# Attention-half schedule: interleaved Haar terms on ScalarE and GpSimd, and split divide and second-norm statistics on VectorE

A Trainium2 kernel in raw Bass, reviewed for correctness before it was run.

## The reference

~~~python
import numpy as np
import jax
import jax.numpy as jnp
def _softmax(x, axis=-1):
    return jax.nn.softmax(x, axis=axis)
def _gelu(x):
    return jax.nn.gelu(x, approximate=True)
def _silu(x):
    return jax.nn.silu(x)
def _sigmoid(x):
    return jax.nn.sigmoid(x)
def _layernorm(x, axis=-1, eps=1e-05):
    m = jnp.mean(x, axis=axis, keepdims=True)
    v = jnp.var(x, axis=axis, keepdims=True)
    return (x - m) / jnp.sqrt(v + eps)
def _scatter_add(tgt, idx, src, axis=0):
    return tgt.at[idx].add(src)
def _segment_sum(src, seg, n):
    return jax.ops.segment_sum(src, seg, n)
kernel_name = 'mk_audio_tower_d1_tok_audfeat1024_r4_caaf2e'
def setup_inputs(seed: int=0):
    np.random.seed(seed)
    _w = jnp.asarray
    def _rec_inputs():
        import jax
        import jax.numpy as jnp
        _rk = jax.random.key(seed)
        x = -0.000154596 + 0.999967 * jax.random.normal(jax.random.fold_in(_rk, 1), (64, 256, 64), jnp.float32)
        return x
    x = _rec_inputs()
    def _L0_tok_setup():
        import jax, jax.numpy as jnp
        import numpy as np
        BS, NX, CN = (32, 4096, 64)
        key = jax.random.key(seed)
        k1, k2 = jax.random.split(key)
        x = jax.random.normal(k1, (BS, NX, CN), dtype=jnp.float32)
        haar_ker = jax.random.normal(k2, (4, 4), dtype=jnp.float32)
        return {'x': x, 'haar_ker': haar_ker}
    _L0_tok_all = _L0_tok_setup()
    _L0_tok_in = {k: v for k, v in _L0_tok_all.items() if k in ('haar_ker',)}
    del _L0_tok_all
    def _L0_attn_setup():
        import math
        import jax, jax.numpy as jnp
        import numpy as np
        EMBED_DIM = 256
        NUM_HEADS = 16
        HEAD_DIM = EMBED_DIM // NUM_HEADS
        def _xavier(key, fan_in, fan_out):
            lim = math.sqrt(6.0 / (fan_in + fan_out))
            return jax.random.uniform(key, (fan_out, fan_in), jnp.float32, -lim, lim)
        key = jax.random.key(seed)
        kx, kq, kk, kv, ko = jax.random.split(key, 5)
        B, L = (4, 512)
        x = jax.random.normal(kx, (B, L, EMBED_DIM), jnp.float32)
        return {'x': x, 'wq': _xavier(kq, EMBED_DIM, EMBED_DIM), 'bq': jnp.zeros((EMBED_DIM,), jnp.float32), 'wk': _xavier(kk, EMBED_DIM, EMBED_DIM), 'bk': jnp.zeros((EMBED_DIM,), jnp.float32), 'wv': _xavier(kv, EMBED_DIM, EMBED_DIM), 'bv': jnp.zeros((EMBED_DIM,), jnp.float32), 'wo': _xavier(ko, EMBED_DIM, EMBED_DIM), 'bo': jnp.zeros((EMBED_DIM,), jnp.float32)}
    _L0_attn_all = _L0_attn_setup()
    _L0_attn_in = {k: v for k, v in _L0_attn_all.items() if k in ('wq', 'bq', 'wk', 'bk', 'wv', 'bv', 'wo', 'bo')}
    del _L0_attn_all
    def _L0_ffn_setup():
        import jax, jax.numpy as jnp
        import numpy as np
        BLOCK = 32
        W_BITS = 4
        ACT_BITS = 16
        def act_qdq(x):
            qmax = 2.0 ** (ACT_BITS - 1) - 1.0
            scale = jnp.maximum(jnp.max(jnp.abs(x)) / qmax, 1e-12)
            return jnp.clip(jnp.round(x / scale), -qmax - 1.0, qmax) * scale
        def fixed_qdq_u16(x):
            scale = 1.0 / 65536.0
            return jnp.clip(jnp.round(x / scale), 0.0, 65535.0) * scale
        def lpbq_dequant(w):
            O, I = w.shape
            qmax = 2.0 ** (W_BITS - 1) - 1.0
            wb = w.reshape(O, I // BLOCK, BLOCK)
            s = jnp.maximum(jnp.max(jnp.abs(wb), axis=-1, keepdims=True) / qmax, 1e-12)
            wq = jnp.clip(jnp.round(wb / s), -qmax - 1.0, qmax) * s
            return wq.reshape(O, I)
        key = jax.random.key(seed)
        k1, k2, k3, k4 = jax.random.split(key, 4)
        B, S, H, I = (2, 1024, 256, 768)
        x = jax.random.normal(k1, (B, S, H), jnp.float32)
        w_gate = jax.random.normal(k2, (I, H), jnp.float32) * 0.02
        w_up = jax.random.normal(k3, (I, H), jnp.float32) * 0.02
        w_down = jax.random.normal(k4, (H, I), jnp.float32) * 0.02
        return {'x': x, 'w_gate': w_gate, 'w_up': w_up, 'w_down': w_down}
    _L0_ffn_all = _L0_ffn_setup()
    _L0_ffn_in = {k: v for k, v in _L0_ffn_all.items() if k in ('w_gate', 'w_up', 'w_down')}
    del _L0_ffn_all
    return {'x': x, 'L0_tok_haar_ker': _L0_tok_in['haar_ker'], 'L0_attn_wq': _L0_attn_in['wq'], 'L0_attn_bq': _L0_attn_in['bq'], 'L0_attn_wk': _L0_attn_in['wk'], 'L0_attn_bk': _L0_attn_in['bk'], 'L0_attn_wv': _L0_attn_in['wv'], 'L0_attn_bv': _L0_attn_in['bv'], 'L0_attn_wo': _L0_attn_in['wo'], 'L0_attn_bo': _L0_attn_in['bo'], 'L0_ffn_w_gate': _L0_ffn_in['w_gate'], 'L0_ffn_w_up': _L0_ffn_in['w_up'], 'L0_ffn_w_down': _L0_ffn_in['w_down']}
def reference(x, L0_tok_haar_ker, L0_attn_wq, L0_attn_bq, L0_attn_wk, L0_attn_bk, L0_attn_wv, L0_attn_bv, L0_attn_wo, L0_attn_bo, L0_ffn_w_gate, L0_ffn_w_up, L0_ffn_w_down):
    import jax
    import jax.numpy as jnp
    def _L0_tok_ref(x, haar_ker):
        import jax, jax.numpy as jnp
        import numpy as np
        BS, NX, CN = (32, 4096, 64)
        bs, nx, cn = x.shape
        cl = nx // 4
        xb = jnp.transpose(x, (0, 2, 1)).reshape(bs, cn, cl, 4)
        r = jnp.einsum('bclj,kj->blkc', xb, haar_ker)
        return r.reshape(bs, cl, 4 * cn)
    def _L0_attn_ref(x, wq, bq, wk, bk, wv, bv, wo, bo):
        import math
        import jax, jax.numpy as jnp
        import numpy as np
        EMBED_DIM = 256
        NUM_HEADS = 16
        HEAD_DIM = EMBED_DIM // NUM_HEADS
        def _xavier(key, fan_in, fan_out):
            lim = math.sqrt(6.0 / (fan_in + fan_out))
            return jax.random.uniform(key, (fan_out, fan_in), jnp.float32, -lim, lim)
        B, L, D = x.shape
        H, Dh = (NUM_HEADS, HEAD_DIM)
        def proj(w, b):
            return (jnp.einsum('bld,ed->ble', x, w) + b).reshape(B, L, H, Dh).transpose(0, 2, 1, 3)
        q, k, v = (proj(wq, bq), proj(wk, bk), proj(wv, bv))
        scale = 1.0 / math.sqrt(H)
        scores = jnp.einsum('bhqd,bhkd->bhqk', q, k) * scale
        attn = jax.nn.softmax(scores, axis=-1)
        out = jnp.einsum('bhqk,bhkd->bhqd', attn, v)
        out = out.transpose(0, 2, 1, 3).reshape(B, L, D)
        return jnp.einsum('bld,ed->ble', out, wo) + bo
    def _L0_ffn_ref(x, w_gate, w_up, w_down):
        import jax, jax.numpy as jnp
        import numpy as np
        BLOCK = 32
        W_BITS = 4
        ACT_BITS = 16
        def act_qdq(x):
            qmax = 2.0 ** (ACT_BITS - 1) - 1.0
            scale = jnp.maximum(jnp.max(jnp.abs(x)) / qmax, 1e-12)
            return jnp.clip(jnp.round(x / scale), -qmax - 1.0, qmax) * scale
        def fixed_qdq_u16(x):
            scale = 1.0 / 65536.0
            return jnp.clip(jnp.round(x / scale), 0.0, 65535.0) * scale
        def lpbq_dequant(w):
            O, I = w.shape
            qmax = 2.0 ** (W_BITS - 1) - 1.0
            wb = w.reshape(O, I // BLOCK, BLOCK)
            s = jnp.maximum(jnp.max(jnp.abs(wb), axis=-1, keepdims=True) / qmax, 1e-12)
            wq = jnp.clip(jnp.round(wb / s), -qmax - 1.0, qmax) * s
            return wq.reshape(O, I)
        x = act_qdq(x)
        up = act_qdq(x @ lpbq_dequant(w_up).T)
        gate = act_qdq(x @ lpbq_dequant(w_gate).T)
        sig = fixed_qdq_u16(jax.nn.sigmoid(gate))
        gate = act_qdq(gate * sig)
        o = act_qdq(gate * up)
        return o @ lpbq_dequant(w_down).T
    h = _L0_tok_ref(x, L0_tok_haar_ker)
    h = h + _L0_attn_ref(_layernorm(h, axis=-1), L0_attn_wq, L0_attn_bq, L0_attn_wk, L0_attn_bk, L0_attn_wv, L0_attn_bv, L0_attn_wo, L0_attn_bo)
    h = h + _L0_ffn_ref(_layernorm(h, axis=-1), L0_ffn_w_gate, L0_ffn_w_up, L0_ffn_w_down)
    return h
_drawn_inputs = setup_inputs
def setup_inputs(seed=0):
    import zlib
    import numpy as np
    out = dict(_drawn_inputs(seed))
    spreads = {'L0_attn_bq': (0.0, 0.8),
     'L0_attn_bk': (0.0, 0.8),
     'L0_attn_bv': (0.0, 0.1),
     'L0_attn_bo': (0.0, 0.1)}
    factors = {'L0_ffn_w_gate': 4.677, 'L0_ffn_w_up': 4.629, 'L0_ffn_w_down': 4.631}
    for name, (base, spread) in spreads.items():
        noise = np.random.default_rng([zlib.crc32(name.encode()), seed]).standard_normal(out[name].shape)
        drawn = base * np.exp(spread * noise) if base else spread * noise
        out[name] = jnp.asarray(drawn.astype(out[name].dtype))
    for name, factor in factors.items():
        out[name] = (out[name] * factor).astype(out[name].dtype)
    return out
~~~

## The kernel before

This version passed the check below.

Parts that the change does not touch are left out, as marked.

~~~python
from contextlib import ExitStack
import concourse.bass as bass
from concourse import mybir
F32 = mybir.dt.float32
F16 = mybir.dt.float16
I16 = mybir.dt.int16
U16 = mybir.dt.uint16
I32 = mybir.dt.int32
U32 = mybir.dt.uint32
ALU = mybir.AluOpType
ACT = mybir.ActivationFunctionType
AX = mybir.AxisListType
P = 128
B, L, D = 64, 64, 256
T = B * L
H, DH = 16, 16
KT = D // P
FI = 768
MT = FI // P
NT = 4
GT = NT * P
G = T // GT
HB = P // DH
HP = H // 2
VW = 2 * (DH + 1)
BLOCK = 32
WTOP = 512.0
XTOP = 256.0
QTOP = 16.0
QMAX = 32767.0
TERMS_AT = ((0, 1), (2, 3), (), ())
ACT_FIRST, ACT_LAST = ((0, 1), (0, 1), (0, 1), (0,)), ((), (), (), (1,))
DVE_FIRST, DVE_LAST = ((0, 1), (), (), (0,)), ((), (0, 1), (0, 1), (1,))
BANKS = 4
NTERM = 3
PARTS = ((0, 0), (0, 1), (1, 0))
EPS = 1e-5
TINY = 1e-12
def linear(f, it):
    if isinstance(it, int):
        return f(it)
    a, b = f(1), f(2)
    return it * (b - a) + (2 * a - b) if b != a else a
def wait(eng, sem, f, it, plain=None):
    v = linear(f, it)
    if not isinstance(v, int):
# ... lines 47 to 85 left out
def attend(nc, t, w):
    order, number = bank_plan()
    with ExitStack() as ctx:
        sb = lambda name, shape, dt: ctx.enter_context(nc.sbuf_tensor(name, shape, dt))
        sem = lambda name: ctx.enter_context(nc.semaphore(name))
# ... lines 91 to 116 left out
        scores = ctx.enter_context(nc.psum_tensor("scores", [P, H * L], F32))
        turn_p = [ctx.enter_context(nc.psum_tensor(f"turn_p{i}", [P, 4, P], F32)) for i in range(2)]
        general = [ctx.enter_context(nc.psum_tensor(f"general{i}", [P, 512], F32)) for i in range(BANKS)]
        NW = MT * D
# ... lines 121 to 124 left out
        NB = NW // BLOCK
# ... lines 126 to 176 left out
        bo_set = sem("bo_set")
        def power_ps(first):
            return general[1] if first == 0 else turn_bank[3]
        def group(gs):
            return lambda it: 2 * it + gs
        carrier = sem("carrier")
        def use_of(kind, gs, n):
            if kind in ("turn", "proj", "vals"):
                return lambda i: (kind, 2 * i + gs, n)
            return lambda i: (kind, 8 * i + 4 * gs + n, 0)
        def bank(kind, gs, n, it):
            found = {number[use_of(kind, gs, n)(i)] % BANKS for i in ([it] if isinstance(it, int) else range(1, G // 2 - 1))}
            assert len(found) == 1
# ... lines 190 to 192 left out
        def run(engine, step):
# ... lines 194 to 200 left out
            for gs in range(2):
                for p in range(NT):
                    step(G // 2 - 1, gs, p)
        def last(it, gs, ahead):
            return isinstance(it, int) and 2 * it + gs + ahead >= G
        def tile(gs, p):
            return lambda it: 8 * it + 4 * gs + p
        def prior(it, gs, p, back):
            u = 4 * gs + p - back
            if isinstance(it, int) and 8 * it + u < 0:
# ... lines 211 to 213 left out
        def _(sp):
            def load_x(it, gs):
                g = group(gs)
                wait(sp, term_done, lambda i: 16 * (g(i) - 1), it, plain=carrier)
                sp.dma_start(xin[gs % 2][:], x_rows[:, bass.ds(linear(lambda i: NT * g(i), it), NT), :]).then_inc(x_in[gs % 2], 16)
            def spread_keys(it, gs):
                g = group(gs)
                wait(sp, lo_qk, lambda i: 4 * g(i) + 2, it)
                wait(sp, hi_qk, lambda i: 4 * g(i) + 2, it, plain=carrier)
                wait(sp, scored, lambda i: 4 * (g(i) - 1), it)
                for hh in range(HB):
# ... lines 225 to 240 left out
        @block.gpsimd
        def _(pool):
            def rstd_of(it, gs):
                g = group(gs)
                s = gs % 2
                wait(pool, aggr_done, lambda i: 4 * (g(i) + 1), it, plain=carrier)
                wait(pool, xn_done, lambda i: 4 * (g(i) - 1), it, plain=carrier)
                nc.gpsimd.tensor_scalar(rstd[s][:], mean_var[s][:, :, 1], 1.0, EPS, ALU.mult, ALU.add).then_inc(rstd_op, 1)
                wait(pool, rstd_op, lambda i: 3 * g(i) + 1, it, plain=carrier)
                nc.gpsimd.tensor_tensor(rstd[s][:], rstd[s][:], w["neghalf"][:], ALU.pow).then_inc(rstd_op, 1)
                wait(pool, rstd_op, lambda i: 3 * g(i) + 2, it, plain=carrier)
                nc.gpsimd.tensor_scalar(rstd[s][:], rstd[s][:], XTOP, 1.0, ALU.mult, ALU.mult).then_inc(rstd_op, 1)
            def add_terms(it, gs, k):
                g = group(gs)
                h = hres[:, bass.ds(linear(lambda i: NT * g(i), it), NT), k * 64:(k + 1) * 64]
                for j in range(1, 4):
                    wait(pool, term_done, lambda i: 16 * g(i) + 4 * k + j + 1, it)
                    wait(pool, haar_op, lambda i: 12 * g(i) + 3 * k + j - 1, it, plain=carrier)
                    nc.gpsimd.tensor_tensor(h, h, term[(3 * k + j - 1) % NTERM][:], ALU.add).then_inc(haar_op, 1)
            def add_bias(it, gs):
                g = group(gs)
                wait(pool, xn_done, lambda i: 4 * (g(i) + 1), it, plain=carrier)
                for p in range(NT):
                    h = hres[:, bass.ds(linear(lambda i: NT * g(i) + p, it), 1), :].rearrange("p a d -> p (a d)")
                    nc.gpsimd.tensor_tensor(h, h, w["bo"][:], ALU.add).then_inc(hb_done, 1)
            def rstd2_of(it, gs):
                g = group(gs)
                wait(pool, aggr2_done, lambda i: 4 * (g(i) + 1), it, plain=carrier)
                wait(pool, rstd2_op, lambda i: 2 * g(i), it, plain=carrier)
                nc.gpsimd.tensor_scalar(var2[:], mean_var_b[gs % 2][:, :, 1], 1.0, EPS, ALU.mult, ALU.add).then_inc(rstd2_op, 1)
                wait(pool, rstd2_op, lambda i: 2 * g(i) + 1, it, plain=carrier)
                nc.gpsimd.tensor_tensor(w["rstd2"][:, bass.ds(linear(lambda i: NT * g(i), it), NT)], var2[:],
                                        w["neghalf"][:], ALU.pow).then_inc(rstd2_op, 1)
            def split(it, gs, n):
                g = group(gs)
                dst = (kT, qT)[n // 2][gs % 2]
                wait(pool, raw_done, lambda i: 4 * g(i) + n + 1, it, plain=carrier)
                if n == 0:
                    wait(pool, diag_in[gs % 2], lambda i: 16 * HB * (g(i) // 2), it, plain=carrier)
                if n == 2:
                    wait(pool, scored, lambda i: 4 * (g(i) - 1), it, plain=carrier)
                nc.gpsimd.tensor_scalar(dst[:, 0, n % 2, :], raw[:, n % 2, :], 1.0, 1.0, ALU.mult, ALU.mult).then_inc(hi_qk, 1)
                wait(pool, hi_qk, lambda i: 4 * g(i) + n + 1, it, plain=carrier)
                nc.gpsimd.tensor_tensor(dst[:, 1, n % 2, :], raw[:, n % 2, :], dst[:, 0, n % 2, :], ALU.subtract).then_inc(lo_qk, 1)
            nc.gpsimd.memset(w["ident"][:], 0.0).then_inc(const, 1)
            nc.gpsimd.memset(ones, 1.0).then_inc(const, 1)
            nc.gpsimd.memset(w["neghalf"][:], -0.5).then_inc(const, 1)
            pool.wait_ge(const, 1)
            nc.gpsimd.affine_select(out=w["ident"][:], in_=w["ident"][:], compare_op=ALU.not_equal, fill=1.0, base=0,
                                    pattern=[[-1, P]], channel_multiplier=1).then_inc(const, 1)
            pool.wait_ge(const, 4)
            for gs in range(2):
                for k in range(4):
                    add_terms(0, gs, k)
                rstd_of(0, gs)
                if gs == 0:
                    nc.gpsimd.memset(kdiag[0].bitcast(U32), 0).then_inc(zeroed, 1)
                    pool.wait_ge(bo_set, 1)
                add_bias(0, gs)
                if gs == 0:
                    for n in range(4):
                        split(0, 0, n)
            pool.wait_ge(turned_w, len(turns))
            nc.gpsimd.memset(kdiag[1].bitcast(U32), 0).then_inc(zeroed, 1)
            def step(it, gs, p):
                if not last(it, gs, 1) and p in (1, 2):
                    split(it, gs + 1, 2 * p - 2)
                    split(it, gs + 1, 2 * p - 1)
                if not last(it, gs, 2):
                    for k in TERMS_AT[p]:
                        add_terms(it, gs + 2, k)
                if not last(it, gs, 2) and p == 2:
                    rstd_of(it, gs + 2)
                if not last(it, gs, 2) and p == 3:
                    add_bias(it, gs + 2)
                if p == 1 and prior(it, gs, 0, 1):
                    rstd2_of(it, gs - 1)
            run(pool, step)
            rstd2_of(G // 2 - 1, 1)
        @block.scalar
        def _(act):
            def make_terms(it, gs, k):
                g, s = group(gs), gs % 2
                wait(act, x_in[s], lambda i: 16 * (g(i) // 2 + 1), it)
                for j in range(4):
                    src, c = xin[s][:, :, j * 64:(j + 1) * 64], w["haar"][:, 4 * k + j:4 * k + j + 1]
                    if j == 0:
                        dst = hres[:, bass.ds(linear(lambda i: NT * g(i), it), NT), k * 64:(k + 1) * 64]
                    else:
                        wait(act, haar_op, lambda i: 12 * g(i) + 3 * k + j - NTERM, it)
                        dst = term[(3 * k + j - 1) % NTERM][:]
                    nc.scalar.activation(dst, src, ACT.Copy, scale=c).then_inc(term_done, 1)
            def chunk(it, gs, c, halves=(0, 1)):
                g, s = group(gs), gs % 2
                for half in halves:
                    n = 2 * c + half
                    use = (("turn", "proj", "proj", "vals")[c], n)
                    src = general[bank(use[0], gs, n, it)]
                    wait(act, full, lambda i: number[(use[0], g(i), n)] + 1, it)
                    if c == 0:
                        if half == 0:
                            wait(act, full, lambda i: number[("vals", g(i) - 1, 7)] + 1 if g(i) >= 1 else 0, it)
                        nc.scalar.activation(xnT[:, 0, half, :], src[:], ACT.Copy).then_inc(hi_x, 1)
                    elif c in (1, 2):
# ... lines 345 to 349 left out
                    else:
                        v = src[:].rearrange("p (t q h d) -> p t q h d", t=2, q=HP, h=2)
                        if half == 0:
                            wait(act, full, lambda i: number[("pv", 4 * g(i) - 5, 0)] + 1 if g(i) >= 2 else 0, it)
                            act.wait_ge(ones_set, 6)
                        for hh in range(2):
# ... lines 356 to 359 left out
            def turn_prob(it, gs, p):
                u = tile(gs, p)
                s = p % 2
                for j in range(2):
                    wait(act, turned_p, lambda i: 2 * u(i) + j + 1, it)
                    wait(act, full, lambda i: number[("pv", u(i) - 2, 0)] + 1 if u(i) >= 2 else 0, it)
                    nc.scalar.activation(probT[s][:, 4 * j:4 * j + 4, :], turn_p[j][:], ACT.Copy).then_inc(probT_done, 1)
            def turn_att(it, gs, p):
# ... lines 368 to 370 left out
                wait(act, full, lambda i: number[("turn_o", u(i), 0)] + 1, it)
                wait(act, full, lambda i: number[("out", u(i) - 2, 0)] + 1 if u(i) >= 2 else 0, it)
                for kt in range(KT):
                    nc.scalar.activation(attT[s][:, kt, :], general[bk][:, kt * P:(kt + 1) * P], ACT.Identity,
                                         bias=w["bias"][:, 4 + kt:5 + kt], scale=w["value_scale"][:, 0:1]).then_inc(attT_done, 1)
            def exp(it, gs, p):
                u = tile(gs, p)
                wait(act, shifted, lambda i: u(i) + 1, it)
                nc.scalar.activation(prob[p % 2][:], prob[p % 2][:], ACT.Exp, scale=w["score_scale"][:, 0:1]).then_inc(exp_done, 1)
            def high_parts(todo, first):
                for n, (srcs, dst, (kt, cols), col) in enumerate(todo, first):
                    src = turn_bank[n % 4][:, 0:P * len(srcs)]
                    act.wait_ge(turned_w, n + 1)
                    if dst is w["o"]:
                        nc.scalar.activation(dst[:, kt, cols], src, ACT.Copy).then_inc(hi_w, 1)
                    else:
                        nc.scalar.activation(dst[0][:, kt, cols], src, ACT.Identity, scale=w["wtop"][:, col:col + 1]).then_inc(hi_w, 1)
            act.dma_start(rows_in[0:1, 16:], t["bo"].rearrange("(a d) -> a d", a=1)).then_inc(small_in[1], 16)
            for j, name in enumerate(("bq", "bk", "bv")):
                act.dma_start(bias_rows[2 * j:2 * j + 2, :], t[name].rearrange("(a p) -> a p", p=P)).then_inc(small_in[1], 16)
            for j, name in enumerate(("w_gate", "w_up")):
                act.dma_start(ffn_nat[j], t[name].rearrange("(a p) i -> p a i", p=P)).then_inc(ffn_in[j], 16)
            act.dma_start(ffn_nat[2], t["w_down"].rearrange("(a p) i -> p a i", p=P)).then_inc(ffn_in[2], 16)
            act.wait_ge(powers_of, 1)
            for k in range(4):
                make_terms(0, 0, k)
            act.wait_ge(scaled, 1)
            high_parts(attn_turns, 0)
            for c in range(4):
                chunk(0, 0, c)
            for k in range(4):
                make_terms(0, 1, k)
            act.wait_ge(scaled, 2)
            high_parts(ffn_turns, len(attn_turns))
            def step(it, gs, p):
                if (q := prior(it, gs, p, 1)):
                    turn_prob(it, *q)
                if (q := prior(it, gs, p, 2)):
                    turn_att(it, *q)
                if not last(it, gs, 1):
                    chunk(it, gs + 1, p, ACT_FIRST[p])
                exp(it, gs, p)
                if not last(it, gs, 1):
                    chunk(it, gs + 1, p, ACT_LAST[p])
                if not last(it, gs, 2):
                    for k in TERMS_AT[p]:
                        make_terms(it, gs + 2, k)
            run(act, step)
            turn_prob(G // 2 - 1, 1, 3)
            turn_att(G // 2 - 1, 1, 2)
            turn_att(G // 2 - 1, 1, 3)
        @block.vector
        def _(dve):
            for i in range(2):
                nc.vector.memset(vals[i][:], 0.0).then_inc(ones_set, 1)
            dve.wait_ge(ones_set, 2)
            for i in range(2):
                nc.vector.memset(vals[i][0:L, :, :, DH:DH + 1], 1.0).then_inc(ones_set, 1)
                nc.vector.memset(vals[i][L:P, :, :, VW - 1:VW], 1.0).then_inc(ones_set, 1)
            done = [0]
            def small(ins):
                done[0] += 1
                ins.then_inc(vec, 1)
                dve.wait_ge(vec, done[0])
            def powers(first, shown):
                dve.wait_ge(small_ps, shown)
                small(nc.vector.tensor_reduce(top[:, 0:1], power_ps(first)[0:3, 0:P], AX.X, ALU.max))
# ... lines 438 to 447 left out
            def quantise_weights(j):
# ... lines 449 to 458 left out
                dve.sem_inc(ffn_ready, 1)
            def low_parts(todo, first):
                for n, (srcs, dst, (kt, cols), col) in enumerate(todo, first):
                    if dst is not w["o"]:
# ... lines 463 to 487 left out
            def norm_stats(it, gs):
                g, s = group(gs), gs % 2
                dve.wait_ge(haar_op, linear(lambda i: 12 * g(i) + 12, it))
                wait(dve, aggr_done, lambda i: 4 * g(i), it, plain=carrier)
                for p in range(NT):
                    h = hres[:, bass.ds(linear(lambda i: NT * g(i) + p, it), 1), :].rearrange("p a d -> p (a d)")
                    nc.vector.bn_stats(stats[:, p, :], h).then_inc(stats_done, 1)
                wait(dve, xn_done, lambda i: 4 * (g(i) - 1), it)
                for p in range(NT):
                    wait(dve, stats_done, lambda i: 4 * g(i) + p + 1, it, plain=carrier)
                    nc.vector.bn_aggr(mean_var[s][:, p, :], stats[:, p, :]).then_inc(aggr_done, 1)
            def normalise(it, gs):
                g, s = group(gs), gs % 2
                wait(dve, rstd_op, lambda i: 3 * (g(i) + 1), it)
                wait(dve, full, lambda i: number[("turn", g(i) - 1, 1)] + 1 if g(i) >= 1 else 0, it)
                for p in range(NT):
                    h = hres[:, bass.ds(linear(lambda i: NT * g(i) + p, it), 1), :].rearrange("p a d -> p (a d)")
                    nc.vector.tensor_scalar(xn[:, p, :], h, mean_var[s][:, p, 0:1], rstd[s][:, p:p + 1],
                                            ALU.subtract, ALU.mult).then_inc(xn_done, 1)
            def chunk(it, gs, c, halves=(0, 1)):
                g, s = group(gs), gs % 2
                for half in halves:
                    n = 2 * c + half
                    if c == 0:
                        bk = bank("turn", gs, n, it)
                        wait(dve, full, lambda i: number[("turn", g(i), n)] + 1, it)
                        wait(dve, hi_x, lambda i: 2 * g(i) + half + 1, it)
                        nc.vector.tensor_tensor(xnT[:, 1, half, :], general[bk][:], xnT[:, 0, half, :],
                                                ALU.subtract).then_inc(lo_x, 1)
                    elif c in (1, 2):
                        continue
                    else:
                        bk = bank("vals", gs, n, it)
                        v = general[bk][:].rearrange("p (t q h d) -> p t q h d", t=2, q=HP, h=2)
                        wait(dve, full, lambda i: number[("vals", g(i), n)] + 1, it)
                        if half == 0:
                            wait(dve, full, lambda i: number[("pv", 4 * g(i) - 5, 0)] + 1 if g(i) >= 2 else 0, it)
                        for hh in range(2):
                            cols = slice(hh * (DH + 1), hh * (DH + 1) + DH)
                            dst = vals[s][L * hh:L * hh + L, :, :, cols].rearrange("p (t b) q d -> p t b q d", b=2)
                            nc.vector.tensor_copy(dst[:, 2 * half:2 * half + 2, 1],
                                                  v[L:P, :, :, hh, :]).then_inc(vals_dve, 1)
            def shift(it, gs, p):
                u, s = tile(gs, p), p % 2
                wait(dve, scored, lambda i: u(i) + 1, it)
                sc = scores[:].rearrange("p (h k) -> p h k", k=L)
                nc.vector.tensor_reduce(rowmax[s][:], sc, AX.X, ALU.max).then_inc(max_done, 1)
                wait(dve, max_done, lambda i: u(i) + 1, it)
                wait(dve, turned_p, lambda i: 2 * (u(i) - 1), it)
                nc.vector.tensor_tensor(prob[s][:].rearrange("p (h k) -> p h k", k=L), sc,
                                        rowmax[s][:].unsqueeze(2).broadcast_to([P, H, L]), ALU.subtract).then_inc(shifted, 1)
            def divide(it, gs, p):
                u, s = tile(gs, p), p % 2
                bk = bank("pv", gs, p, it)
                pv = general[bk][:, 0:HP * VW].rearrange("p (h c) -> p h c", c=DH + 1)
                wait(dve, full, lambda i: number[("pv", u(i), 0)] + 1, it)
                nc.vector.reciprocal(rden[s][:], pv[:, :, DH]).then_inc(rden_done, 1)
                wait(dve, rden_done, lambda i: u(i) + 1, it)
                wait(dve, full, lambda i: number[("turn_o", u(i) - 2, 0)] + 1 if u(i) >= 2 else 0, it)
                nc.vector.tensor_tensor(att[s][:].rearrange("p (h d) -> p h d", d=DH), pv[:, :, 0:DH],
                                        rden[s][:].unsqueeze(2).broadcast_to([P, H, DH]), ALU.mult).then_inc(att_done, 1)
            def residual(it, gs, p):
                u, s = tile(gs, p), p % 2
                bk = bank("out", gs, p, it)
                h = hres[:, bass.ds(linear(lambda i: u(i), it), 1), :].rearrange("p a d -> p (a d)")
                wait(dve, full, lambda i: number[("out", u(i), 0)] + 1, it)
                wait(dve, hb_done, lambda i: u(i) + 1, it)
                nc.vector.tensor_tensor(h, general[bk][:, 0:D], h, ALU.add).then_inc(h_done, 1)
                wait(dve, aggr2_done, lambda i: u(i) - 1, it)
                wait(dve, h_done, lambda i: u(i) + 1, it, plain=carrier)
                nc.vector.bn_stats(stats2[s][:], h).then_inc(stats2_done, 1)
                if p == 0:
                    wait(dve, kept2, lambda i: u(i) // 4 - 1, it)
                    wait(dve, rstd2_op, lambda i: 2 * (u(i) // 4 - 1), it)
                wait(dve, stats2_done, lambda i: u(i) + 1, it, plain=carrier)
                nc.vector.bn_aggr(mean_var_b[gs % 2][:, p, :], stats2[s][:]).then_inc(aggr2_done, 1)
            def largest(it, gs):
                g = group(gs)
                wait(dve, rstd2_op, lambda i: 2 * (g(i) + 1), it)
                nc.vector.tensor_copy(w["mean2"][:, bass.ds(linear(lambda i: NT * g(i), it), NT)],
                                      mean_var_b[gs % 2][:, :, 0]).then_inc(kept2, 1)
                wait(dve, kept2, lambda i: g(i) + 1, it)
                for half in range(2):
                    wait(dve, max2_done, lambda i: 2 * g(i) + half + 1, it)
                    for p in range(2):
                        n = linear(lambda i: NT * g(i) + 2 * half + p, it)
                        h = hres[:, bass.ds(n, 1), :].rearrange("p a d -> p (a d)")
                        nc.vector.tensor_scalar(xn2[:, p, :], h, w["mean2"][:, bass.ds(n, 1)],
                                                w["rstd2"][:, bass.ds(n, 1)], ALU.subtract, ALU.mult).then_inc(xn2_done, 1)
                    wait(dve, xn2_done, lambda i: 4 * g(i) + 2 * half + 2, it)
                    nc.vector.tensor_reduce(w["xmax"][:, bass.ds(linear(lambda i: 2 * g(i) + half, it), 1)], xn2[:], AX.XY,
# ... lines 579 to 593 left out
            norm_stats(0, 1)
            normalise(0, 1)
            low_parts(ffn_turns, len(attn_turns))
            dve.sem_inc(max2_done, 1)
            def step(it, gs, p):
                shift(it, gs, p)
                if not last(it, gs, 1):
                    chunk(it, gs + 1, p, DVE_FIRST[p])
                if (q := prior(it, gs, p, 1)):
                    divide(it, *q)
                if p == 3 and not last(it, gs, 2):
                    normalise(it, gs + 2)
                if not last(it, gs, 1):
                    chunk(it, gs + 1, p, DVE_LAST[p])
                if (q := prior(it, gs, p, 2)):
                    residual(it, *q)
                if p == 2 and not last(it, gs, 2):
                    norm_stats(it, gs + 2)
                if p == 1 and prior(it, gs, 1, 8):
                    largest(it, gs - 2)
                if p == 3 and last(it, gs, 1):
                    largest(it, 0)
            run(dve, step)
            divide(G // 2 - 1, 1, 3)
            residual(G // 2 - 1, 1, 2)
            residual(G // 2 - 1, 1, 3)
            largest(G // 2 - 1, 1)
        @block.tensor
        def _(pe):
            def begin(kind, gs, n, it):
                readers = {"turn": lambda g, n: ((hi_x, 2 * g + n + 1), (lo_x, 2 * g + n + 1)),
                           "proj": lambda g, n: ((raw_done, 4 * g + n - 1),),
                           "vals": lambda g, n: ((vals_act, 4 * g + 2 * n - 10), (vals_dve, 4 * g + 2 * n - 10)),
                           "pv": lambda u, _: ((att_done, u + 1),),
                           "turn_o": lambda u, _: ((attT_done, 2 * u + 2),),
                           "out": lambda u, _: ((h_done, u + 1),)}
                def former(i):
                    at = number[use_of(kind, gs, n)(i)] - BANKS
# ... lines 632 to 711 left out
            def project(it, gs, p):
# ... lines 713 to 717 left out
                done.then_inc(full, 1)
            def show_powers(first):
                pe.wait_ge(peaks_w, first // 3 + 1)
                nc.tensor.transpose(power_ps(first)[0:3, 0:P], colmax[:, first:first + 3], w["ident"][:]).then_inc(small_ps, 1)
                pe.wait_ge(powers_of, first // 3 + 2)
                nc.tensor.matmul(power_ps(first)[:, P:P + 6], ones, diag, start=True, stop=True).then_inc(small_ps, 1)
            def turn_weights(todo, first):
                for n, (srcs, _, _, _) in enumerate(todo, first):
                    if n >= 4:
                        pe.wait_ge(hi_w, n - 3)
                        pe.wait_ge(lo_w, sum(1 for g in turns[:n - 3] if g[1] is not w["o"]))
                    for i, src in enumerate(srcs):
                        last = nc.tensor.transpose(turn_bank[n % 4][:, i * P:(i + 1) * P], src, w["ident"][:])
                    last.then_inc(turned_w, 1)
            pe.wait_ge(const, 4)
            pe.wait_ge(small_in[0], 16)
            nc.tensor.matmul(general[0][:, 0:16], ones[0:1, :], rows_in[:, 0:16], start=True, stop=True).then_inc(small_ps, 1)
            pe.wait_ge(small_in[1], 64)
            nc.tensor.matmul(general[2][:, 0:D], ones[0:1, :], rows_in[:, 16:], start=True, stop=True).then_inc(small_ps, 1)
            nc.tensor.transpose(general[3][:, 0:6], bias_rows, w["ident"][0:6, 0:6]).then_inc(small_ps, 1)
            show_powers(0)
            pe.wait_ge(attn_in, 64)
            turn_weights(attn_turns, 0)
            pe.wait_ge(hi_w, len(attn_turns))
            pe.wait_ge(lo_w, len(attn_turns) - KT)
            for c in range(4):
                chunk(0, 0, c)
# ... lines 745 to 747 left out
            turn_weights(ffn_turns, len(attn_turns))
            pe.wait_ge(hi_w, len(turns))
            pe.wait_ge(lo_w, len(turns) - KT)
            def step(it, gs, p):
                score(it, gs, p)
# ... lines 753 to 770 left out
def build(nc, t, out):
    with ExitStack() as ctx:
        sb = lambda name, shape, dt: ctx.enter_context(nc.sbuf_tensor(name, shape, dt))
# ... lines 774 to 789 left out
def feed(nc, t, w, out):
    with ExitStack() as ctx:
        sb = lambda name, shape, dt: ctx.enter_context(nc.sbuf_tensor(name, shape, dt))
        sem = lambda name: ctx.enter_context(nc.semaphore(name))
        NJ = MT // 2
        ON_VECTOR, ON_POOL = (0, 2), (1,)
        AHEAD = 2
        W = 2 * GT
        up_spill = nc.dram_tensor("up_spill", (G, NJ, P, W), F32, kind="Internal").ap()
# ... lines 799 to 801 left out
        OQ = 2 * MT * GT
# ... lines 803 to 817 left out
        banks = ctx.enter_context(nc.psum_tensor("banks", [P, MT, GT], F32))
        turn = [ctx.enter_context(nc.psum_tensor(f"turn{i}", [P, GT], F32)) for i in range(2)]
# ... lines 820 to 861 left out
        def free(eng, done, done_p, n, j):
            if j in ON_VECTOR:
                eng.wait_ge(done, n * len(ON_VECTOR) + (ON_VECTOR.index(j) + 1))
            else:
                eng.wait_ge(done_p, n * len(ON_POOL) + (ON_POOL.index(j) + 1))
        def blocks(i):
            for h in range(2):
# ... lines 869 to 872 left out
        def _(sp):
            with sp.Fori(0, G) as n:
                for j in range(NJ):
                    sp.wait_ge(up_out, n * NJ + (j + 1 + NJ))
                    sp.sem_inc(carrier, 1)
                    sp.dma_start(up_spill[bass.ds(n, 1), j].rearrange("a p f -> p (a f)"), up_stage[:, j, :]).then_inc(spilled[j], 16)
            for j in range(NJ):
                sp.wait_ge(spilled[j], 16 * G + 16)
            sp.wait_ge(up_max, NJ * G + NJ)
            with sp.Fori(0, G) as n:
                for j in range(NJ):
                    if j in ON_VECTOR:
                        sp.wait_ge(up_ints, n * len(ON_VECTOR) + (ON_VECTOR.index(j) + 1))
                    else:
                        sp.wait_ge(up_ints_act, n + 1)
                    sp.sem_inc(carrier, 1)
                    sp.dma_start(up_stage[:, j, :], up_spill[bass.ds(n, 1), j].rearrange("a p f -> p (a f)")).then_inc(fetched[j], 16)
            rows = out.rearrange("b l d -> (b l) d").rearrange("(n p) f -> p n f", p=P)
            with sp.Fori(0, G) as n:
                sp.wait_ge(summed, n * NT + 3 * NT)
                sp.sem_inc(carrier, 1)
                sp.dma_start(rows[:, bass.ds(n * NT, NT), :], w["hres"][:, bass.ds(n * NT, NT), :]).then_inc(stored, 16)
            sp.wait_ge(stored, 16 * G)
        @block.gpsimd
        def _(pool):
# ... lines 898 to 900 left out
            pool.sem_inc(outer_p, len(ON_POOL))
            nc.gpsimd.memset(one[:], 1.0).then_inc(one_set, 1)
            pool.wait_ge(ready, 2)
            with pool.Fori(0, G) as n:
                for j in range(NJ):
                    free(pool, prod, prod_p, n, j)
                    pool.wait_ge(sig_done, n * NJ + (j + 1))
                    pool.sem_inc(carrier, 1)
                    nc.gpsimd.tensor_scalar(int_b[j], sig[j][:], 65536.0, 1.0, ALU.mult, ALU.mult).then_inc(sig_ints, 1)
                    if j in ON_POOL:
                        pool.wait_ge(sig_ints, n * NJ + (j + 1 + NJ))
                        pool.sem_inc(carrier, 1)
                        nc.gpsimd.tensor_scalar(sig_wide, int_b[j], 1.0, 1.0, ALU.mult, ALU.mult).then_inc(widened, 1)
                for j in ON_POOL:
                    pool.wait_ge(gate_ints, n * NJ + (j + 1))
                    pool.wait_ge(widened, n + 1)
                    pool.sem_inc(carrier, 1)
                    nc.gpsimd.tensor_tensor(product(j, n), wide(int_a[j]), wide(sig_wide), ALU.mult).then_inc(prod_p, 1)
            pool.wait_ge(ready, 3)
            with pool.Fori(0, G) as n:
                for j in ON_VECTOR:
                    free(pool, outer, outer_p, n, j)
                    pool.wait_ge(fetched[j], n * 16 + 16)
                    pool.sem_inc(carrier, 1)
                    nc.gpsimd.tensor_scalar(up_int[j], up_stage[:, j, :], every("to_u"), 1.0, ALU.mult, ALU.mult).then_inc(up_ints, 1)
                pool.wait_ge(prod_ints, n * NJ + NJ)
                pool.wait_ge(up_ints_act, n + 2)
                pool.sem_inc(carrier, 1)
                nc.gpsimd.tensor_tensor(product(1, n), wide(int_a[1]), wide(sig_wide), ALU.mult).then_inc(outer_p, 1)
        @block.scalar
        def _(act):
# ... lines 932 to 959 left out
            def take_gate_int(n, j):
                n, j, _ = block_at(n, j)
                free(act, prod, prod_p, n, j)
                nc.scalar.activation(wide(int_a[j]), tile2(j, n), ACT.Copy, scale=every("to_g")).then_inc(gate_ints, 1)
            def sigmoids(n, last):
                for j in range(NJ):
                    act.wait_ge(gate_ints, n * NJ + (j + 1))
# ... lines 967 to 995 left out
        def _(dve):
            done = [0]
            def step(ins):
                done[0] += 1
                ins.then_inc(small, 1)
                dve.wait_ge(small, done[0])
            def scalar(name, first, second, *ops):
                at = lambda v: sc[0:1, cell[v]:cell[v] + 1] if isinstance(v, str) else v
                step(nc.vector.tensor_scalar(at(name), at(first), at(second), *ops))
# ... lines 1005 to 1031 left out
            def normalise(n):
                if not (isinstance(n, int) and n == 0):
                    dve.wait_ge(turned, n * KT)
                for tt in range(NT):
                    h = w["hres"][:, bass.ds(n * NT + tt, 1), :].rearrange("p a d -> p (a d)")
                    nc.vector.tensor_scalar(xn2[:, tt * D:(tt + 1) * D], h, w["mean2"][:, bass.ds(n * NT + tt, 1)],
                                            w["rstd2"][:, bass.ds(n * NT + tt, 1)], ALU.subtract, ALU.mult).then_inc(xn_done, 1)
            normalise(0)
            peak([w["xmax"]])
# ... lines 1041 to 1073 left out
            def up_peak(n, j):
                n, j, b = block_at(n, j)
                dve.wait_ge(up_out, b + 1 + NJ)
                largest(umax, n, j, wide(up_stage[:, j, :]), up_max)
            def products(n, last):
                for k, j in enumerate(ON_VECTOR + ON_POOL):
                    if j in ON_VECTOR:
# ... lines 1081 to 1102 left out
            with dve.Fori(0, G) as n:
                for j in ON_VECTOR:
                    dve.wait_ge(prod_ints, n * NJ + (ON_VECTOR.index(j) + 1))
                    dve.wait_ge(up_ints, n * len(ON_VECTOR) + (ON_VECTOR.index(j) + 1 + len(ON_VECTOR)))
                    nc.vector.tensor_tensor(tile2(j, n), wide(int_a[j]), wide(up_int[j]), ALU.mult).then_inc(outer, 1)
                for j in ON_VECTOR + ON_POOL:
# ... lines 1109 to 1116 left out
            def split_o(i, h):
                for n, j, s, b in list(blocks(i))[h * NJ:(h + 1) * NJ]:
                    dve.wait_ge(o_ints, b + 1)
                    dst = oq[h]
                    nc.vector.tensor_copy(dst[:, 0, 2 * j:2 * j + 2, :], wide(int_a[s])).then_inc(o_his, 1)
                    dve.wait_ge(o_his, b + 1)
                    nc.vector.tensor_tensor(dst[:, 1, 2 * j:2 * j + 2, :], wide(int_a[s]), dst[:, 0, 2 * j:2 * j + 2, :],
# ... lines 1124 to 1202 left out
NAMES = {"x": "x", "L0_tok_haar_ker": "haar", "L0_attn_wq": "wq", "L0_attn_bq": "bq", "L0_attn_wk": "wk",
         "L0_attn_bk": "bk", "L0_attn_wv": "wv", "L0_attn_bv": "bv", "L0_attn_wo": "wo", "L0_attn_bo": "bo",
         "L0_ffn_w_gate": "w_gate", "L0_ffn_w_up": "w_up", "L0_ffn_w_down": "w_down"}
def kernel(**inputs):
# ... lines 1207 to 1211 left out
    for name, short in NAMES.items():
        a = _np.ascontiguousarray(inputs[name])
        arrays[f"in_{short}"] = a
        t[short] = nc.dram_tensor(f"in_{short}", a.shape, mybir.dt.from_np(a.dtype), kind="ExternalInput").ap()
    out = nc.dram_tensor("out_0", (B, L, D), F32, kind="ExternalOutput").ap()
# ... lines 1217 to 1220 left out
~~~

## The change

The change hides same-engine latency in the attention half. Haar terms are now made and added for two column blocks alternately, so each GpSimd add need not wait for the one just before it, and three terms move ahead of `exp`. On VectorE the reciprocal and its multiply are separated by `normalise`. The second-norm `bn_stats` and `bn_aggr` run one step later, placed around the two halves of `shift`, and the GpSimd `rstd2_of` moves to p == 2 to match.

~~~diff
--- before.py
+++ after.py
@@ -27,9 +27,11 @@
 WTOP = 512.0
 XTOP = 256.0
 QTOP = 16.0
 QMAX = 32767.0
-TERMS_AT = ((0, 1), (2, 3), (), ())
+TERMS = tuple((k, j) for pair in ((0, 1), (2, 3)) for j in range(4) for k in pair)
+TERMS_AT = ((0, 8), (8, 16), (16, 16), (16, 16))
+TERMS_BEFORE_EXP = 3
 ACT_FIRST, ACT_LAST = ((0, 1), (0, 1), (0, 1), (0,)), ((), (), (), (1,))
 DVE_FIRST, DVE_LAST = ((0, 1), (), (), (0,)), ((), (0, 1), (0, 1), (1,))
 BANKS = 4
 NTERM = 3
@@ -249,15 +251,20 @@
                 wait(pool, rstd_op, lambda i: 3 * g(i) + 1, it, plain=carrier)
                 nc.gpsimd.tensor_tensor(rstd[s][:], rstd[s][:], w["neghalf"][:], ALU.pow).then_inc(rstd_op, 1)
                 wait(pool, rstd_op, lambda i: 3 * g(i) + 2, it, plain=carrier)
                 nc.gpsimd.tensor_scalar(rstd[s][:], rstd[s][:], XTOP, 1.0, ALU.mult, ALU.mult).then_inc(rstd_op, 1)
-            def add_terms(it, gs, k):
+            def add_terms(it, gs, terms):
                 g = group(gs)
-                h = hres[:, bass.ds(linear(lambda i: NT * g(i), it), NT), k * 64:(k + 1) * 64]
-                for j in range(1, 4):
-                    wait(pool, term_done, lambda i: 16 * g(i) + 4 * k + j + 1, it)
-                    wait(pool, haar_op, lambda i: 12 * g(i) + 3 * k + j - 1, it, plain=carrier)
-                    nc.gpsimd.tensor_tensor(h, h, term[(3 * k + j - 1) % NTERM][:], ALU.add).then_inc(haar_op, 1)
+                for n in range(*terms):
+                    k, j = TERMS[n]
+                    if j == 0:
+                        continue
+                    m = sum(1 for _, i in TERMS[:n] if i > 0)
+                    h = hres[:, bass.ds(linear(lambda i: NT * g(i), it), NT), k * 64:(k + 1) * 64]
+                    wait(pool, term_done, lambda i: 16 * g(i) + n + 1, it)
+                    if j > 1:
+                        wait(pool, haar_op, lambda i: 12 * g(i) + m - 1, it, plain=carrier)
+                    nc.gpsimd.tensor_tensor(h, h, term[m % NTERM][:], ALU.add).then_inc(haar_op, 1)
             def add_bias(it, gs):
                 g = group(gs)
                 wait(pool, xn_done, lambda i: 4 * (g(i) + 1), it, plain=carrier)
                 for p in range(NT):
@@ -289,10 +296,9 @@
             nc.gpsimd.affine_select(out=w["ident"][:], in_=w["ident"][:], compare_op=ALU.not_equal, fill=1.0, base=0,
                                     pattern=[[-1, P]], channel_multiplier=1).then_inc(const, 1)
             pool.wait_ge(const, 4)
             for gs in range(2):
-                for k in range(4):
-                    add_terms(0, gs, k)
+                add_terms(0, gs, (0, len(TERMS)))
                 rstd_of(0, gs)
                 if gs == 0:
                     nc.gpsimd.memset(kdiag[0].bitcast(U32), 0).then_inc(zeroed, 1)
                     pool.wait_ge(bo_set, 1)
@@ -306,30 +312,32 @@
                 if not last(it, gs, 1) and p in (1, 2):
                     split(it, gs + 1, 2 * p - 2)
                     split(it, gs + 1, 2 * p - 1)
                 if not last(it, gs, 2):
-                    for k in TERMS_AT[p]:
-                        add_terms(it, gs + 2, k)
+                    add_terms(it, gs + 2, TERMS_AT[p])
                 if not last(it, gs, 2) and p == 2:
                     rstd_of(it, gs + 2)
                 if not last(it, gs, 2) and p == 3:
                     add_bias(it, gs + 2)
-                if p == 1 and prior(it, gs, 0, 1):
+                if p == 2 and prior(it, gs, 0, 1):
                     rstd2_of(it, gs - 1)
             run(pool, step)
             rstd2_of(G // 2 - 1, 1)
         @block.scalar
         def _(act):
-            def make_terms(it, gs, k):
+            def make_terms(it, gs, terms):
                 g, s = group(gs), gs % 2
-                wait(act, x_in[s], lambda i: 16 * (g(i) // 2 + 1), it)
-                for j in range(4):
+                if terms[0] == 0 and terms[1] > 0:
+                    wait(act, x_in[s], lambda i: 16 * (g(i) // 2 + 1), it)
+                for n in range(*terms):
+                    k, j = TERMS[n]
                     src, c = xin[s][:, :, j * 64:(j + 1) * 64], w["haar"][:, 4 * k + j:4 * k + j + 1]
                     if j == 0:
                         dst = hres[:, bass.ds(linear(lambda i: NT * g(i), it), NT), k * 64:(k + 1) * 64]
                     else:
-                        wait(act, haar_op, lambda i: 12 * g(i) + 3 * k + j - NTERM, it)
-                        dst = term[(3 * k + j - 1) % NTERM][:]
+                        m = sum(1 for _, i in TERMS[:n] if i > 0)
+                        wait(act, haar_op, lambda i: 12 * g(i) + m + 1 - NTERM, it)
+                        dst = term[m % NTERM][:]
                     nc.scalar.activation(dst, src, ACT.Copy, scale=c).then_inc(term_done, 1)
             def chunk(it, gs, c, halves=(0, 1)):
                 g, s = group(gs), gs % 2
                 for half in halves:
@@ -391,16 +399,14 @@
             for j, name in enumerate(("w_gate", "w_up")):
                 act.dma_start(ffn_nat[j], t[name].rearrange("(a p) i -> p a i", p=P)).then_inc(ffn_in[j], 16)
             act.dma_start(ffn_nat[2], t["w_down"].rearrange("(a p) i -> p a i", p=P)).then_inc(ffn_in[2], 16)
             act.wait_ge(powers_of, 1)
-            for k in range(4):
-                make_terms(0, 0, k)
+            make_terms(0, 0, (0, len(TERMS)))
             act.wait_ge(scaled, 1)
             high_parts(attn_turns, 0)
             for c in range(4):
                 chunk(0, 0, c)
-            for k in range(4):
-                make_terms(0, 1, k)
+            make_terms(0, 1, (0, len(TERMS)))
             act.wait_ge(scaled, 2)
             high_parts(ffn_turns, len(attn_turns))
             def step(it, gs, p):
                 if (q := prior(it, gs, p, 1)):
@@ -408,14 +414,17 @@
                 if (q := prior(it, gs, p, 2)):
                     turn_att(it, *q)
                 if not last(it, gs, 1):
                     chunk(it, gs + 1, p, ACT_FIRST[p])
+                first, end = TERMS_AT[p]
+                middle = first + (TERMS_BEFORE_EXP if p == 0 else 0)
+                if not last(it, gs, 2):
+                    make_terms(it, gs + 2, (first, middle))
                 exp(it, gs, p)
                 if not last(it, gs, 1):
                     chunk(it, gs + 1, p, ACT_LAST[p])
                 if not last(it, gs, 2):
-                    for k in TERMS_AT[p]:
-                        make_terms(it, gs + 2, k)
+                    make_terms(it, gs + 2, (middle, end))
             run(act, step)
             turn_prob(G // 2 - 1, 1, 3)
             turn_att(G // 2 - 1, 1, 2)
             turn_att(G // 2 - 1, 1, 3)
@@ -513,11 +522,9 @@
                         wait(dve, full, lambda i: number[("turn", g(i), n)] + 1, it)
                         wait(dve, hi_x, lambda i: 2 * g(i) + half + 1, it)
                         nc.vector.tensor_tensor(xnT[:, 1, half, :], general[bk][:], xnT[:, 0, half, :],
                                                 ALU.subtract).then_inc(lo_x, 1)
-                    elif c in (1, 2):
-                        continue
-                    else:
+                    elif c == 3:
                         bk = bank("vals", gs, n, it)
                         v = general[bk][:].rearrange("p (t q h d) -> p t q h d", t=2, q=HP, h=2)
                         wait(dve, full, lambda i: number[("vals", g(i), n)] + 1, it)
                         if half == 0:
@@ -531,18 +538,26 @@
                 u, s = tile(gs, p), p % 2
                 wait(dve, scored, lambda i: u(i) + 1, it)
                 sc = scores[:].rearrange("p (h k) -> p h k", k=L)
                 nc.vector.tensor_reduce(rowmax[s][:], sc, AX.X, ALU.max).then_inc(max_done, 1)
+                if (q := prior(it, gs, p, 3)):
+                    stats_of_h(it, *q)
                 wait(dve, max_done, lambda i: u(i) + 1, it)
                 wait(dve, turned_p, lambda i: 2 * (u(i) - 1), it)
                 nc.vector.tensor_tensor(prob[s][:].rearrange("p (h k) -> p h k", k=L), sc,
                                         rowmax[s][:].unsqueeze(2).broadcast_to([P, H, L]), ALU.subtract).then_inc(shifted, 1)
+                if (q := prior(it, gs, p, 3)):
+                    total_stats_of_h(it, *q)
             def divide(it, gs, p):
                 u, s = tile(gs, p), p % 2
                 bk = bank("pv", gs, p, it)
                 pv = general[bk][:, 0:HP * VW].rearrange("p (h c) -> p h c", c=DH + 1)
                 wait(dve, full, lambda i: number[("pv", u(i), 0)] + 1, it)
                 nc.vector.reciprocal(rden[s][:], pv[:, :, DH]).then_inc(rden_done, 1)
+            def weighted(it, gs, p):
+                u, s = tile(gs, p), p % 2
+                bk = bank("pv", gs, p, it)
+                pv = general[bk][:, 0:HP * VW].rearrange("p (h c) -> p h c", c=DH + 1)
                 wait(dve, rden_done, lambda i: u(i) + 1, it)
                 wait(dve, full, lambda i: number[("turn_o", u(i) - 2, 0)] + 1 if u(i) >= 2 else 0, it)
                 nc.vector.tensor_tensor(att[s][:].rearrange("p (h d) -> p h d", d=DH), pv[:, :, 0:DH],
                                         rden[s][:].unsqueeze(2).broadcast_to([P, H, DH]), ALU.mult).then_inc(att_done, 1)
@@ -552,11 +567,16 @@
                 h = hres[:, bass.ds(linear(lambda i: u(i), it), 1), :].rearrange("p a d -> p (a d)")
                 wait(dve, full, lambda i: number[("out", u(i), 0)] + 1, it)
                 wait(dve, hb_done, lambda i: u(i) + 1, it)
                 nc.vector.tensor_tensor(h, general[bk][:, 0:D], h, ALU.add).then_inc(h_done, 1)
+            def stats_of_h(it, gs, p):
+                u, s = tile(gs, p), p % 2
+                h = hres[:, bass.ds(linear(lambda i: u(i), it), 1), :].rearrange("p a d -> p (a d)")
                 wait(dve, aggr2_done, lambda i: u(i) - 1, it)
                 wait(dve, h_done, lambda i: u(i) + 1, it, plain=carrier)
                 nc.vector.bn_stats(stats2[s][:], h).then_inc(stats2_done, 1)
+            def total_stats_of_h(it, gs, p):
+                u, s = tile(gs, p), p % 2
                 if p == 0:
                     wait(dve, kept2, lambda i: u(i) // 4 - 1, it)
                     wait(dve, rstd2_op, lambda i: 2 * (u(i) // 4 - 1), it)
                 wait(dve, stats2_done, lambda i: u(i) + 1, it, plain=carrier)
@@ -602,8 +622,10 @@
                 if (q := prior(it, gs, p, 1)):
                     divide(it, *q)
                 if p == 3 and not last(it, gs, 2):
                     normalise(it, gs + 2)
+                if (q := prior(it, gs, p, 1)):
+                    weighted(it, *q)
                 if not last(it, gs, 1):
                     chunk(it, gs + 1, p, DVE_LAST[p])
                 if (q := prior(it, gs, p, 2)):
                     residual(it, *q)
@@ -614,10 +636,15 @@
                 if p == 3 and last(it, gs, 1):
                     largest(it, 0)
             run(dve, step)
             divide(G // 2 - 1, 1, 3)
+            weighted(G // 2 - 1, 1, 3)
             residual(G // 2 - 1, 1, 2)
-            residual(G // 2 - 1, 1, 3)
+            for p in (1, 2, 3):
+                if p == 3:
+                    residual(G // 2 - 1, 1, 3)
+                stats_of_h(G // 2 - 1, 1, p)
+                total_stats_of_h(G // 2 - 1, 1, p)
             largest(G // 2 - 1, 1)
         @block.tensor
         def _(pe):
             def begin(kind, gs, n, it):
~~~

## The check

The check is the build for the chip, then a run in the instruction-level simulator with its race detector on. The run must end, and the outputs must be finite and agree with the reference within bounds. The ways it can end:

A. it passes
B. a data race: two accesses to the same memory (SBUF, PSUM or DRAM) that nothing orders, a PSUM bank conflict among them
C. a semaphore race: a wait that different increments can meet, or an increment or clear that is not ordered with a wait and can change what the wait sees
D. deadlock or hang: instructions wait on each other for ever, whether the build finds the cycle, the simulator stops, or the run times out
E. NaN or inf turns up in an output or on the way
F. wrong values: finite, but they differ from the reference by more than the check allows
G. a read of memory that was never written or still holds another tile's data, or an access out of bounds
H. the build refuses the kernel: no space, an operand or instruction that the hardware rules do not allow, or a check of the builder such as low-precision accumulation
I. the chip stops the program with an error

## The review, before the run

Sizes: G = 8 groups, 32 tiles, u = 8·it + 4·gs + p.

**Haar counts.** `TERMS` has 16 entries, 12 of them with j > 0. `term_done` still rises 16 per group and `haar_op` 12, so `load_x` and `norm_stats` keep correct targets. `TERMS_AT` covers 0–8 and 8–16. ScalarE makes 0–3 and 3–8 at p = 0, then 8–16 at p = 1, each term once.

**Term buffers.** `term[m % NTERM]` was last read by add m-3. ScalarE waits for `12 * g(i) + m + 1 - NTERM`, which is m-2 adds, so add m-3 has finished. GpSimd reads after `term_done >= 16g + n + 1`. Safe.

**h between adds.** Adjacent adds use different k, so they touch disjoint 64-column blocks. The previous add for the same k is m-2. The wait `12 * g(i) + m - 1` covers it. For j = 1 the only earlier writer is ScalarE's j = 0 term, which `term_done` covers. Several GpSimd adds may be in flight on one semaphore, as `add_bias` already does with `hb_done`.

**x_in.** One wait at n = 0 remains. Later pieces follow it in ScalarE order. It now precedes exp(4g). `load_x(g+2)` needs only the terms of group g, made two groups earlier, so no cycle follows.

**Second-norm statistics.**
- Tile u-3 is handled in step u, and its residual ran in step u-1. `h_done` orders the read of h.
- `stats2[s]` is reused after `aggr2_done >= u-1`, the aggregate of u-2.
- Tile 28 falls in step 31. The tail does 29, 30 and 31, with residual 31 before its statistics. All 32 tiles are counted once.

**rstd2 and largest.**
- Tile 4g+3 aggregates in step 4g+6, which is p = 2 of the next group. That matches `if p == 2 and prior(it, gs, 0, 1)`.
- `largest(6)` in step 31 needs `rstd2_op` 14. GpSimd gets there at group 7, p = 2, after `aggr2_done` 28 from step 30.
- `mean_var_b` reuse for group g starts in step 4g+3. It waits for `kept2` g-1, set by `largest(g-2)` in step 4g+1, and for `rstd2_op` 2(g-1).

**Delayed multiply.** `weighted(4g+2)` now follows `normalise(g+2)`. That waits for GpSimd's `rstd_of(g+2)`, which needs `norm_stats` from step p = 2 and the splits fed by ScalarE's chunk at p = 2. pv(4g+2) needs ScalarE's `turn_prob` in the following step. The p = 2 projections therefore cannot depend on att(4g+2), and there is no cycle. The pv bank stays held until `att_done`, and `rden` keeps its `rden_done` wait.

**Indices and numerics.** `prior(..., 3)` gives gs = -1 at the lowest, and `gs % 2` and `tile` handle that. Each k still sums j in the same order. Shapes, dtypes and PSUM use are unchanged.

**Least trust.** The weakest place is the GpSimd add for j == 1. Inside the loop its last wait is `wait(pool, term_done, lambda i: 16 * g(i) + n + 1, it)`, with no `plain=carrier`. In every GpSimd loop shown of the earlier version, and before every `bn_stats`, `bn_aggr` and DMA with a loop-dependent address, a `carrier` increment stands between a register-valued wait and the instruction. If such a wait may not ride on a GpSimd `tensor_tensor`, the build refuses n = 2, 3, 10 and 11.

Against this, ScalarE and VectorE instructions with loop-dependent addresses carry such waits freely. `spread_keys` also ends with an uncarried register wait on `scored` before its DMA loop, whose body is not shown, in code that passed. The body of `wait` is not shown, so this cannot be closed from the text. The ordering itself is right either way.

Chances: A 0.54, B 0.04, C 0.03, D 0.04, E 0.01, F 0.02, G 0.01, H 0.30, I 0.01.

Forecast: A.

## The result

The version passed the check.

## Why

Two runs are shown: the earlier version passed, and so did this one. No run leaves a part out, so what a single wait is worth is read from the code. Each slip below is not run.

**Term buffers.** The twelve adds of a group are numbered by `m`. Add m reads `term[m % NTERM]`, which add m-3 read before it. ScalarE waits for `12 * g(i) + m + 1 - NTERM`, that is 12g + m - 2, so adds up to m-3 are counted. At m = 0 this is 12g - 2, which covers the previous group's add 9. Without the `+ 1`, ScalarE could overwrite a term while add m-3 still reads it: a race.

**Sums in h.** Within a pair of blocks k alternates, so the last add to the same 64 columns is m-2. The wait `12 * g(i) + m - 1` covers adds up to m-2. At j = 1 only ScalarE's j = 0 write precedes, and `16 * g(i) + n + 1` on `term_done` covers it. A target one lower would leave two dependent adds unordered. For each k the order of j is still 0 to 3, so the sums keep their rounding order.

**Counts.** The ranges (0, 3), (3, 8) and (8, 16) give 16 terms per group on ScalarE. GpSimd makes 12 adds from (0, 8) and (8, 16). `load_x` and `norm_stats` therefore keep targets that are met.

**Second-norm statistics.** Step u handles tile u-3, whose residual ran in step u-1. The `h_done` wait in `stats_of_h` orders the read. There u is the tile itself, and `aggr2_done` at u-1 or more frees `stats2[s]`. In the unrolled end, step 31 handles tile 28 and the tail handles 29, 30 and 31, with residual 31 before its statistics. Without p = 1 in the tail, `aggr2_done` could not reach the 32 that `rstd2_of(G // 2 - 1, 1)` waits for: a hang.

**rstd2 and its readers.** Tile 4g+3 is aggregated in step 4g+6, where `rstd2_of` now stands. `largest` for that group comes in step 4g+9, or in step 31 for group 6, so `rstd2_op` can get there first. `mean_var_b` for group g is first written in step 4g+3. The copy of group g-2 is made in step 4g+1 and is required through `kept2`.

**Reciprocal and multiply.** `rden_done` still stands before the multiply in `weighted`. The bank of pv stays held until `att_done`, which `begin` names as its reader. Between the two, `normalise` waits for GpSimd's `rstd_of`. What that needs from ScalarE, through the splits, stands in ScalarE's program before `turn_prob` of tile 4g+2.

**Not settled.** Most of the body of `wait`, the bank plan and most of the SP and TensorE programs are not printed. That no cycle runs through them rests on the pass. The pass also shows that the build takes the j = 1 adds, whose last wait has no `plain=carrier`. What that argument is for elsewhere stays open. Whether the new order is faster is not shown.

## On a chip

A simulator pass says nothing of any time the new order may save, which nothing shown measures. The Trainium skill's VectorE page reports stale same-engine reads on the chip where no semaphore or other Vector instruction intervenes. The new code keeps waits such as `rden_done`, `max_done` and `stats2_done` between those writes and reads, but a run on a chip is not shown.

## The review in hindsight

The forecast was right. What decided it was the arithmetic on `m`: the add before last on the same k, the three term buffers, and the 16 and 12 increments per group. The placing of tile 4g+3 in step 4g+6, together with the list of tail tiles, closed the other large risk.

The weak point was the 0.30 on a refused build for the j = 1 adds. The review held some evidence against it, though from other engines: ScalarE and VectorE instructions with loop-dependent addresses already carry such waits in code that passed. What remained was a suspicion from a pattern, since most of the body of `wait` is left out, and the pass closed it for these adds.

One step was shorter than it looks. "`load_x(g+2)` needs only the terms of group g" shows that its wait can be met, but not where that load stands in SP's order, which is not printed. The pass covers that part.

## What to carry to other kernels

When independent chains are interleaved on one engine, number the operations in their new issue order and work out each wait again: once for the last operation on the same data, once for the last reader of the rotating buffer. When a stage is moved a step later, list which tile each step handles, extend the tail after the loop, and check that every consumer's step still comes after it. When a dependent pair is split by other work, keep the wait at the second half.
